# A change to a kernel

A Trainium2 kernel in Tile. Each change is traced through the code before it is run; then its result is given, and at the end why.

## The kernel

This version passes the check below. Parts that the changes do not touch are left out, as marked.

~~~python
import math
from contextlib import ExitStack
import concourse.bass as bass
import concourse.tile as tile
from concourse import mybir
from concourse._compat import with_exitstack
F32 = mybir.dt.float32
BF = mybir.dt.bfloat16
I32 = mybir.dt.int32
AF = mybir.ActivationFunctionType
OP = mybir.AluOpType
AX = mybir.AxisListType
PSUM = bass.MemoryType.PSUM
# ... lines 14 to 16 left out
def slot_caps(n_nodes, n_edges, folded):
    nb = -(-n_nodes // 128)
# ... lines 19 to 25 left out
    for b in range(nb):
# ... lines 27 to 31 left out
def kernel_body(ctx: ExitStack, tc: tile.TileContext, x, src, dst, xe, ea, t_emb,
# ... lines 33 to 36 left out
    ve, ac, pe, po, sy = nc.vector, nc.scalar, nc.tensor, nc.gpsimd, nc.sync
    N, D = x.shape
    E = src.shape[0]
    NB = -(-N // 128)
    NP = NB * 128
    LASTP = N - (NB - 1) * 128
    LB = NB - 1
    FOLD = NP - N if NB >= 12 else 0
    ORDER = [1, LB] + list(range(2, 8)) + [0] + list(range(8, LB)) if FOLD else list(range(NB))
    KB = slot_caps(N, E, FOLD)
    KMAX = max(KB)
    KTOP = KB[0] + 1 if FOLD else round(E / N + 2.8 * math.sqrt(E / N))
    KEYS = max(KTOP - KB[LB] + 1, 4)
    assert KMAX <= 64 and E > 128
    T = -(-E // 128)
    OHT = 26 if T % 26 == 0 else max(k for k in range(1, 27) if T % k == 0)
    EP = E + 128
    KP = -(-N // 256)
    NC = 2 * KP
    NN = 256 * KP
    FAR = NN
    GMAX = -(-KMAX // 4)
    SUMK = sum(KB)
    KOFF = [sum(KB[:b]) for b in range(NB)]
    ctx.enter_context(tc.manual_schedule())
    const = ctx.enter_context(tc.tile_pool(name="const", bufs=1))
# ... lines 63 to 65 left out
    def gather(o, table, idx, bound=None):
        r = po.indirect_dma_start(out=o, out_offset=None, in_=table,
# ... lines 68 to 71 left out
    def scatter(table, idx, i, bound=None, group=None):
        if group and group[-1] is last_dma[0]:
            po.memset(pad1, 0.0)
        r = po.indirect_dma_start(out=table, out_offset=bass.IndirectOffsetOnAxis(ap=idx, axis=0),
# ... lines 76 to 86 left out
    def bc(ap, n, d):
        return ap[:, :, None].to_broadcast([128, n, d])
# ... lines 89 to 92 left out
    cnt_d = dram("cnt", [NN, 1], I32)
    rk_d = dram("rk", [NN, 1], I32)
    xn_d = dram("xn", [NN, 130])
    b1_d = dram("b1t", [NN, 132])
# ... lines 97 to 99 left out
    eat_s = dram("eats", [NP, GMAX * 128], BF)
# ... lines 101 to 106 left out
    ov1_d = dram("ov1", [NP, 128])
# ... lines 108 to 112 left out
    def prs(t):
        return t.rearrange("p (k r) -> p k r" if len(t.shape) == 2 else "p (k r) c -> p k r c", r=2)
    def blk(t, b):
        return t[b * 128:(b + 1) * 128, :]
    def cst(name, shape, dt=F32):
        return const.tile(shape, dt, name=name)
    ident = cst("ident", [128, 128])
    identb = cst("identb", [128, 128], BF)
    ones = cst("ones", [128, 128])
    epsc = cst("epsc", [128, 1])
    iota_j = cst("iota_j", [128, 64])
    iota_b = cst("iota_b", [128, NC])
    pidx = cst("pidx", [128, 1])
    ltri = cst("ltri", [128, 128])
    caps_t = cst("caps", [128, NB])
    degT = cst("degT", [128, NB])
    startT = cst("startT", [128, NB], I32)
    nT = cst("nT", [128, NB], I32)
    nX = cst("nX", [128, 1], I32)
    permF = cst("permF", [128, NB, 3])
    mdegT = cst("mdegT", [128, NB])
    rdegT = cst("rdegT", [128, NB])
    pad1 = cst("pad1", [1, 1])
    idx_all = cst("idx_all", [128, SUMK], I32)
    unsT = cst("unsT", [128, 1])
    cumE = cst("cumE", [128, NB])
    cumI = cst("cumI", [128, NB])
    capE = cst("capE", [128, NB])
    regs = const.tile([1, 4], I32, name="regs")
    setup = ExitStack()
    wrk = setup.enter_context(tc.tile_pool(name="setup", bufs=1))
    hp = setup.enter_context(tc.tile_pool(name="hist", bufs=1))
    ppt = setup.enter_context(tc.tile_pool(name="ppt", bufs=2, space=PSUM))
    NAT0, NAT1 = 4, 8
    npl = setup.enter_context(tc.tile_pool(name="nat", bufs=1))
    npr = setup.enter_context(tc.tile_pool(name="natr", bufs=2))
    srch = ExitStack()
    sp = srch.enter_context(tc.tile_pool(name="srch", bufs=1))
    rp = srch.enter_context(tc.tile_pool(name="recp", bufs=2))
    spp = srch.enter_context(tc.tile_pool(name="srchp", bufs=3, space=PSUM))
    rows1 = (E - 1) // T
    R0 = min(96, rows1 // 32 * 32)
    dstX = hp.tile([128, T + 1], I32, name="dstX")
    dstT = dstX[:, :T]
    ve.memset(dstX[R0:128, E - 127 * T if rows1 == 127 else 0:], float(FAR))
    if rows1:
        sy.dma_start(dstX[:rows1, :], dap(dst, 0, [[T, rows1], [1, T + 1]]))
    for p in range(rows1, -(-E // T)):
        sy.dma_start(dstX[p:p + 1, :min(T + 1, E - p * T)], dap(dst, p * T, [[T, 1], [1, min(T + 1, E - p * T)]]))
    def row_tile(name, n):
        return cst(name, [128, n])
    def load_row(t, ap, n):
        sy.dma_start(t, dap(ap, 0, [[0, 128], [1, n]]))
    w1 = [cst(f"w1{i}", [128, 256]) for i in range(2)]
    wea = [cst(f"wea{i}", [128, 128]) for i in range(2)]
    def load_w1(i, w):
        sy.dma_start(w1[i][:, :128], w[0:128, :])
        sy.dma_start(w1[i][:, 128:], w[128:256, :])
        sy.dma_start(wea[i], dap(w, 256 * 128, [[0, 32], [128, 4], [1, 128]]))
    b1 = [row_tile("b11", 128), row_tile("b12", 128)]
    load_w1(0, c1_w1)
    load_row(b1[0], c1_b1, 128)
    xa = npl.tile([128, NC, 128], F32, name="xa")
    KF = N // 256
    if N < NN:
        po.memset(xa[:, 2 * KF:, :], 0.0)
    for k0, k1 in ((0, KF // 2), (KF // 2, KF)):
        if k1 > k0:
            sy.dma_start(prs(xa[:, 2 * k0:2 * k1, :]), nat(x, k0, k1, 0, 128))
    left = N - 256 * KF
    for r in range(2):
        n = (left + 1 - r) // 2
        if n:
            sy.dma_start(xa[:n, 2 * KF + r, :], dap(x, (256 * KF + r) * 128, [[256, n], [1, 128]]))
    jp = wrk.tile([128, 128], I32, name="jp")
    po.iota(jp, pattern=[[1, 128]], base=0, channel_multiplier=-1)
    po.iota(pidx, pattern=[[0, 1]], base=0, channel_multiplier=1, allow_small_or_imprecise_dtypes=True)
    po.iota(iota_b, pattern=[[1, NC]], base=0, channel_multiplier=0, allow_small_or_imprecise_dtypes=True)
    iota_p = hp.tile([128, 128], F32, name="iota_p")
    po.iota(iota_p, pattern=[[1, 128]], base=0, channel_multiplier=0, allow_small_or_imprecise_dtypes=True)
    iota_pb = hp.tile([128, 128], BF, name="iota_pb")
    po.iota(iota_pb, pattern=[[2, 128]], base=0, channel_multiplier=0, allow_small_or_imprecise_dtypes=True)
    po.iota(iota_j, pattern=[[1, 64]], base=0, channel_multiplier=0, allow_small_or_imprecise_dtypes=True)
    nnat = hp.tile([128, NC], F32, name="nnat")
    po.iota(nnat, pattern=[[256, KP], [1, 2]], base=0, channel_multiplier=2, allow_small_or_imprecise_dtypes=True)
    koff = sp.tile([128, KP], F32, name="koff")
    po.iota(koff, pattern=[[-256, KP]], base=0, channel_multiplier=0, allow_small_or_imprecise_dtypes=True)
    pI = wrk.tile([128, 3], I32, name="pI")
    po.iota(pI[:, 0:1], pattern=[[0, 1]], base=0, channel_multiplier=1)
    d4 = cst("d4", [128, 4])
    po.iota(d4, pattern=[[-32, 4]], base=0, channel_multiplier=1, allow_small_or_imprecise_dtypes=True)
    zi = wrk.tile([128, 5], I32, name="zi")
    po.memset(zi, 0.0)
    sy.dma_start(rec_d[E:E + 128, :], zi)
    z0 = cst("z0", [128, 272])
    po.memset(z0, 0.0)
    po.memset(z0[:, 256:264], -BIG)
    TH = -(-T // 4)
    rparts = []
    for t0 in range(0, T, TH):
        w = min(TH, T - t0)
        sr = rp.tile([128, TH], I32, name="sr", bufs=4)
        er = rp.tile([128, TH, 4], F32, name="er", bufs=4)
        ends = [min(max(E - p * T - t0, 0), w) for p in range(128)]
        nf = sum(1 for e in ends if e == w)
        if nf < 128:
            po.memset(sr, 0.0)
            po.memset(er, 0.0)
        if nf:
            sy.dma_start(sr[:nf, :w], dap(src, t0, [[T, nf], [1, w]]))
            sy.dma_start(er[:nf, :w, :], dap(ea, t0 * 4, [[T * 4, nf], [1, w * 4]]))
        e = ends[nf] if nf < 128 else 0
        if e:
            sy.dma_start(sr[nf:nf + 1, :e], dap(src, nf * T + t0, [[T, 1], [1, e]]))
            sy.dma_start(er[nf:nf + 1, :e, :], dap(ea, (nf * T + t0) * 4, [[T * 4, 1], [1, e * 4]]))
        rparts.append((t0, w, nf, e, sr, er))
    def fill(t, z, b0, nb):
        sy.dma_start(t[b0 * 128:(b0 + nb) * 128, :].rearrange("(b p) c -> p b c", p=128),
                     z[:, None, :].to_broadcast([128, nb, t.shape[1]]))
    def rep_row(name, ap, n):
        t = row_tile(name, n)
        load_row(t, ap, n)
        return t
    cg = [rep_row("cg1", c1_g, 128), rep_row("cg2", c2_g, 128)]
    cbt = [rep_row("cbt1", c1_bt, 128), rep_row("cbt2", c2_bt, 128)]
    def rec_store(k):
        t0, w, nf, e, sr, er = rparts[k]
        rc = rp.tile([128, TH, 5], I32, name="rc")
        ac.copy(rc[:, :w, 0], sr[:, :w])
        ac.copy(rc[:, :w, 1:5].bitcast(F32), er[:, :w, :])
        if nf:
            ac.dma_start(dap(rec_d, t0 * 5, [[T * 5, nf], [1, w * 5]]), rc[:nf, :w, :])
        if e:
            ac.dma_start(dap(rec_d, (nf * T + t0) * 5, [[T * 5, 1], [1, e * 5]]), rc[nf:nf + 1, :e, :])
    ve.tensor_scalar(ident, jp, 0.0, None, op0=OP.is_equal)
    up1 = hp.tile([128, 128], F32, name="up1")
    ve.tensor_scalar(up1, jp, 1.0, None, op0=OP.is_equal)
    dif = sp.tile([128, 128], F32, name="dif")
# ... lines 251 to 256 stand in the diff
    WIN = min(S2 + round(E / N + 6 * math.sqrt(E / N)), E)
    lvI = sp.tile([128, 2, S1], I32, name="lvI")
    heads = dstT.rearrange("p (a b) -> p a b", b=S2)[:, :, 0]
    ve.tensor_scalar(lvI[:, 0], heads, 7, None, op0=OP.arith_shift_right)
    ve.tensor_scalar(lvI[:, 1], heads, 127, None, op0=OP.bitwise_and)
    lv = sp.tile([128, 2, S1], BF, name="lv")
    ve.tensor_copy(lv, lvI)
    rs0 = sp.tile([128, 1], F32, name="rs0")
    ve.tensor_copy(rs0, dstT[:, 0:1])
    rel = sp.tile([128, KP], F32, name="rel")
    ve.tensor_scalar(rel, koff, rs0[:, 0:1], -1.0, op0=OP.add, op1=OP.max)
    relb = sp.tile([128, KP], BF, name="relb")
    ve.tensor_scalar(relb, rel, 256.0, None, op0=OP.min)
    lps = ppt.tile([128, 512], F32, name="tp")
    pe.matmul(lps[:, :2 * S1], lhsT=difb, rhs=lv.rearrange("p a b -> p (a b)"), start=True, stop=True)
    lvd = sp.tile([128, W1], BF, name="lvd")
    ve.memset(lvd[:, 0:1], 1.0)
    ve.tensor_copy(lvd[:, 1:], lps[:, :2 * S1])
    PB = min(512 // W1, -(-KP // 3))
    c2 = sp.tile([128, KP], F32, name="c2")
    cmp_ = sp.tile([128, KP, 128], BF, name="cmp")
    lt2 = sp.tile([128, PB, S1], F32, name="lt2")
    pos = hp.tile([128, KP], F32, name="pos")
    posI = sp.tile([128, KP], I32, name="posI")
    ent = sp.tile([128, KP, WIN], I32, name="ent")
    dst1 = dst.rearrange("(e o) -> e o", o=1)
    evn = prs(nnat)[:, :, 0]
    parts = [(k0, min(PB, KP - k0)) for k0 in range(0, KP, PB)]
    lbq = {}
    def level1(n):
        k0, nk = parts[n]
        ve.tensor_tensor(cmp_[:, k0:k0 + nk, :], slots(iota_pb, nk), bc(relb[:, k0:k0 + nk], nk, 128), OP.is_gt)
# ... lines 289 to 292 left out
    def level2(n):
        k0, nk = parts[n]
        qv = lbq.pop(n)
        l = lt2[:, :nk]
        ve.scalar_tensor_tensor(l, qv[:, :, 1:1 + S1], -128.0, bc(evn[:, k0:k0 + nk], nk, S1),
                                op0=OP.mult, op1=OP.add)
        ve.tensor_tensor(l, qv[:, :, 1 + S1:], l, OP.is_lt)
        ve.tensor_reduce(c2[:, k0:k0 + nk], l, AX.X, OP.add)
        o = pos[:, k0:k0 + nk]
        ve.scalar_tensor_tensor(o, qv[:, :, 0], float(S1), c2[:, k0:k0 + nk], op0=OP.mult, op1=OP.add)
        ve.tensor_scalar(o, o, float(S2), float(-(S1 + 1) * S2), op0=OP.mult, op1=OP.add)
        ve.tensor_scalar(o, o, 0.0, float(E - WIN), op0=OP.max, op1=OP.min)
        ve.tensor_copy(posI[:, k0:k0 + nk], o)
        for k in range(k0, k0 + nk):
            gather(ent[:, k, :], dst1, posI[:, k:k + 1])
    for n in range(len(parts) + 1):
        if n < len(parts):
            level1(n)
        if n:
            level2(n - 1)
    ik = hp.tile([128, KEYS, NC], BF, name="ik")
    po.iota(ik, pattern=[[1, KEYS], [0, NC]], base=0, channel_multiplier=0,
            allow_small_or_imprecise_dtypes=True)
    for b in range(NB):
        po.memset(caps_t[:, b:b + 1], float(KB[b]))
    if FOLD:
        po.memset(caps_t[:FOLD, 0:1], float(KB[0] + KB[LB]))
    lb = hp.tile([128, NC + 2], F32, name="lb")
    ve.memset(lb[:, NC:], float(E))
# ... lines 322 to 334 stand in the diff
    def center(t, n=128):
        m = cmt[:, :n // 16]
# ... lines 337 to 346 stand in the diff
        ve.bn_stats(bst[:, b, :], xa[:, b, :])
    for b in range(NC):
        ve.bn_aggr(bag[:, b, :], bst[:, b, :])
    neg = npl.tile([128, NC], F32, name="neg")
    ve.tensor_scalar(neg, bag[:, :, 0], -1.0, None, op0=OP.mult)
# ... lines 352 to 357 stand in the diff
    grps = [(b0, min(GR, NC - b0)) for b0 in range(0, NC, GR)]
    hts = {}
# ... lines 360 to 367 stand in the diff
        hts[k] = ht
# ... lines 369 to 375 stand in the diff
                      start=True, stop=True)
        for j in range(nb):
            ac.activation(ab[:, j, :], aps[:, j * 128:(j + 1) * 128], AF.Copy, scale=std[:, b0 + j:b0 + j + 1])
        for r in range(2):
            sy.dma_start(nat(b1_d, b0 // 2, (b0 + nb) // 2, 0, 128)[:, :, r], prs(ab[:, :nb, :])[:, :, r])
    ve.reciprocal(std, std)
    ve.tensor_copy(nrm[:, :, 0], std)
# ... lines 383 to 398 stand in the diff
    ve.tensor_scalar(pI[:, 2:3], pI[:, 2:3], 7, None, op0=OP.bitwise_and)
    pF = wrk.tile([128, 3], F32, name="pF")
    ve.tensor_copy(pF, pI)
    cge = wrk.tile([128, 2], F32, name="cge")
    ve.tensor_scalar(cge[:, 0:1], pF[:, 2:3], 2.5, -3.0, op0=OP.is_gt, op1=OP.mult)
    ve.tensor_scalar(cge[:, 1:2], pF[:, 2:3], 5.5, -3.0, op0=OP.is_gt, op1=OP.mult)
    ve.tensor_tensor(pF[:, 2:3], pF[:, 2:3], cge[:, 0:1], OP.add)
    ve.tensor_tensor(pF[:, 2:3], pF[:, 2:3], cge[:, 1:2], OP.add)
    pm3 = cst("pm3", [128, 3])
    ve.tensor_tensor(pm3, iota_j[:, :3], pF[:, 2:3].to_broadcast([128, 3]), OP.is_equal)
    im4 = cst("im4", [128, 4])
    ve.tensor_tensor(im4, iota_j[:, :4], pF[:, 1:2].to_broadcast([128, 4]), OP.is_equal)
    def part_rows(pool, o, w, n):
        r = pool.tile([128, 128], F32, name="prr")
        s = pool.tile([128, 128], F32, name="prs")
        ve.tensor_copy(r[:, :n], w)
        for k in range(3):
            h = pool.tile([128, 128], BF, name="prh")
            ve.tensor_copy(h[:, :n], r[:, :n])
            if k == 0:
                ve.tensor_scalar(s[:, :n], h[:, :n], pm3[:, 0:1], None, op0=OP.mult)
            else:
                ve.scalar_tensor_tensor(s[:, :n], h[:, :n], pm3[:, k:k + 1], s[:, :n], op0=OP.mult, op1=OP.add)
            ve.tensor_tensor(r[:, :n], r[:, :n], h[:, :n], OP.subtract)
        ve.tensor_tensor(o, bc(im4, 4, n), slots(s[:, :n], 4), OP.mult)
    wb = [cst("wb0", [128, 4, 128], BF), cst("wb1", [128, 4, 128], BF)]
    ewb = cst("ewb", [128, 4, 8], BF)
    center(wea[0])
    part_rows(wrk, wb[0], wea[0], 128)
# ... lines 428 to 440 left out
    def weights(pool, pp):
# ... lines 442 to 446 left out
        load_row(b1[1], c2_b1, 128)
# ... lines 448 to 465 left out
        yield
        for t, n in ((w2[0], 128), (b2[0], 128), (w1[1], 256), (b1[1], 128)):
            center(t, n)
# ... lines 469 to 471 left out
        ve.tensor_copy(tb, bc(tsil, 4, 128))
        yield
        tps = pp.tile([128, 512], F32, name="tp", bufs=3)
        for a in range(4):
            pe.matmul(tps[:, :128], lhsT=tb[:, a, :], rhs=tmw[:, a, :], start=(a == 0), stop=(a == 3))
        ve.tensor_tensor(trow, trow, tps[:, :128], OP.add)
        yield
        for t in (wea[1], w2[1], b2[1]):
            center(t)
        yield
        part_rows(pool, wb[1], wea[1], 128)
        yield
        part_rows(pool, ewb, ewr, 8)
        center(oww)
        center(obr)
        yield
        ve.tensor_scalar(qkvw[:, :128], qkvw[:, :128], 0.25, None, op0=OP.mult)
        ve.tensor_scalar(qkvb[:, :128], qkvb[:, :128], 0.25, None, op0=OP.mult)
        hm = pool.tile([128, 4], F32, name="hm")
        ve.tensor_scalar(hm, d4, 0.0, None, op0=OP.is_ge)
        ve.scalar_tensor_tensor(hm, d4, 31.5, hm, op0=OP.is_lt, op1=OP.mult)
        ve.tensor_tensor(hm, hm, aecol.to_broadcast([128, 4]), OP.mult)
        yield
        for i in range(3):
            tps = pp.tile([128, 512], F32, name="tp", bufs=3)
            pe.transpose(tps[:, :128], wl[:, i, :], ident)
            ac.copy(wsd[:, i * 128:(i + 1) * 128] if i < 2 else wed[:, :128], tps[:, :128])
            yield
        tps = pp.tile([128, 512], F32, name="tp", bufs=3)
# ... lines 501 to 508 stand in the diff
    un2 = hp.tile([128, 1], F32, name="un2")
    ve.tensor_reduce(un2, bad, AX.X, OP.max)
    ups = ppt.tile([128, 512], F32, name="tp")
    pe.matmul(ups[:, :1], lhsT=ones, rhs=un1, start=True, stop=False)
    pe.matmul(ups[:, :1], lhsT=ones, rhs=un2, start=False, stop=True)
    ve.tensor_scalar(unsT, ups[:, :1], 0.5, None, op0=OP.is_gt)
    ve.tensor_scalar(regs[0:1, 0:1], unsT[0:1, :], float(T), None, op0=OP.mult)
    ve.tensor_scalar(regs[0:1, 1:2], unsT[0:1, :], float(S2), None, op0=OP.mult)
    ve.tensor_scalar(ltri, jp, 0.0, None, op0=OP.is_gt)
    if FOLD:
        shm = hp.tile([128, 128], F32, name="shm")
        ve.tensor_scalar(shm, jp, float(LASTP), None, op0=OP.is_equal)
        lane = hp.tile([128, 3], F32, name="lane")
        ve.tensor_scalar(lane[:, 0:1], pidx, float(LASTP), None, op0=OP.is_ge)
        ve.tensor_scalar(lane[:, 1:2], lane[:, 0:1], -1.0, 1.0, op0=OP.mult, op1=OP.add)
        ve.tensor_scalar(lane[:, 2:3], lane[:, 0:1], float(KB[0]), None, op0=OP.mult)
    zb = hp.tile([128, NB], F32, name="zb")
    ve.memset(zb, 0.0)
    dn1 = hp.tile([128, 128], F32, name="dn1")
    ve.tensor_scalar(dn1, jp, -1.0, None, op0=OP.is_equal)
    wrp = hp.tile([128, 128], F32, name="wrp")
    ve.tensor_scalar(wrp, jp, 127.0, None, op0=OP.is_equal)
    linb = hp.tile([128, 128], BF, name="linb")
    ve.tensor_scalar(linb, jp, 0.0, None, op0=OP.is_le)
    ve.tensor_scalar(identb, jp, 0.0, None, op0=OP.is_equal)
    KC = min(512 // NC, KEYS)
    zk = hp.tile([128, KC * NC], F32, name="zk")
    ve.memset(zk, 0.0)
    padk = hp.tile([128, NC], F32, name="padk")
    ve.tensor_scalar(padk, nnat, N - 0.5, 2.0 * KEYS, op0=OP.is_gt, op1=OP.mult)
    padr = hp.tile([128, NC], F32, name="padr")
    ve.scalar_tensor_tensor(padr, nnat, N - 0.5, nnat, op0=OP.is_gt, op1=OP.mult)
    srch.close()
    n_uns = nc.values_load(regs[0:1, 0:1], min_val=0, max_val=T)
    n_cnt = nc.values_load(regs[0:1, 1:2], min_val=0, max_val=S2)
    ctr = cst("ctr", [128, 1])
    degc = hp.tile([128, NC], F32, name="degc")
    ve.memset(degc, 0.0)
    with tc.For_i(0, n_cnt) as ci:
        with tc.tile_pool(name="oh", bufs=1) as ohp, tc.tile_pool(name="ohps", bufs=1, space=PSUM) as ohps:
            dc = ohp.tile([128, OHT], I32, name="dc")
            ve.tensor_copy(dc, dstT[:, bass.ds(ci * OHT, OHT)])
            lo = ohp.tile([128, OHT], I32, name="lo")
            od = ohp.tile([128, OHT], I32, name="od")
            hi = ohp.tile([128, OHT], I32, name="hi")
            ve.tensor_scalar(lo, dc, 1, None, op0=OP.arith_shift_right)
            ve.tensor_scalar(lo, lo, 127, None, op0=OP.bitwise_and)
            ve.tensor_scalar(od, dc, 1, None, op0=OP.bitwise_and)
            ve.tensor_scalar(hi, dc, 8, None, op0=OP.arith_shift_right)
            lof = ohp.tile([128, OHT], F32, name="lof")
            odf = ohp.tile([128, OHT], F32, name="odf")
            hif = ohp.tile([128, OHT], F32, name="hif")
            ve.tensor_copy(lof, lo)
            ve.tensor_copy(odf, od)
            ve.tensor_copy(hif, hi)
            ve.scalar_tensor_tensor(hif, hif, 2.0, odf, op0=OP.mult, op1=OP.add)
            ol = ohp.tile([128, OHT, 128], BF, name="ol")
            oh = ohp.tile([128, OHT, NC], BF, name="ohh")
            ve.tensor_tensor(ol, bc(lof, OHT, 128), slots(iota_p, OHT), OP.is_equal)
            ve.tensor_tensor(oh, bc(hif, OHT, NC), slots(iota_b, OHT), OP.is_equal)
            dps = ohps.tile([128, NC], F32, name="dps")
# ... lines 570 to 579 stand in the diff
    pe.matmul(nps[:, :KP], lhsT=wrp, rhs=lbE[:, 1:], start=False, stop=True)
    deg = hp.tile([128, NC], F32, name="deg")
    lbv, degv, degcv = prs(lb[:, :NC]), prs(deg), prs(degc)
    ve.tensor_tensor(degv[:, :, 0], lbv[:, :, 1], lbv[:, :, 0], OP.subtract)
    ve.tensor_tensor(degv[:, :, 1], nps[:, :KP], lbv[:, :, 1], OP.subtract)
    dd = hp.tile([128, NC], F32, name="dd")
    ve.tensor_tensor(dd, degc, deg, OP.subtract)
    ve.scalar_tensor_tensor(deg, dd, unsT[:, 0:1], deg, op0=OP.mult, op1=OP.add)
    key = hp.tile([128, NC], F32, name="key")
    ve.tensor_scalar(key, deg, -1.0, float(KTOP), op0=OP.mult, op1=OP.add)
    keyb = hp.tile([128, NC], BF, name="keyb")
    ve.scalar_tensor_tensor(keyb, key, float(KEYS - 1), padk, op0=OP.min, op1=OP.max)
    rk = setup.enter_context(tc.tile_pool(name="rank", bufs=1))
    spr = setup.enter_context(tc.tile_pool(name="rankp", bufs=3, space=PSUM))
    ko = rk.tile([128, KEYS, NC], BF, name="ko")
    ve.tensor_tensor(ko, slots(keyb, KEYS), ik, OP.is_equal)
    si = rk.tile([128, KEYS, NC], F32, name="si")
    sif = si.rearrange("p a b -> p (a b)")
    kcs = [(c0, min(c0 + KC, KEYS)) for c0 in range(0, KEYS, KC)]
    def keysum(c0, c1, w):
        q = spr.tile([128, 512], F32, name="ks")
        pe.matmul(q[:, :(c1 - c0) * NC].rearrange("p (a b) -> p a b", b=NC), lhsT=w, rhs=ko[:, c0:c1, :],
                  start=True, stop=True)
        return q[:, :(c1 - c0) * NC]
    qs = [keysum(c0, c1, onesb) for c0, c1 in kcs]
    nat_steps(NAT0, NAT1)
    cd2 = hp.tile([128, KP], F32, name="cd2")
    ve.tensor_tensor(cd2, degcv[:, :, 0], degcv[:, :, 1], OP.add)
    pps = ppt.tile([128, 512], F32, name="tp")
    pe.matmul(pps[:, :KP], lhsT=ltri, rhs=cd2, start=True, stop=True)
    bef = hp.tile([128, KP], F32, name="bef")
    ac.copy(bef, pps[:, :KP])
    tps = ppt.tile([128, 512], F32, name="ap")
    pe.matmul(tps[:, :KP], lhsT=ones, rhs=cd2, start=True, stop=True)
    tot = hp.tile([128, KP], F32, name="tot")
    ac.copy(tot, tps[:, :KP])
    for q, (c0, c1) in zip(qs, kcs):
        f0, n = c0 * NC, (c1 - c0) * NC
        ve.tensor_tensor_scan(sif[:, f0:f0 + n], q, zk[:, :n], 0.0 if c0 == 0 else sif[:, f0 - 1:f0], OP.add, OP.add)
    for c0, c1 in kcs:
        q = keysum(c0, c1, linb)
# ... lines 621 to 626 stand in the diff
    rki = rk.tile([128, NC], I32, name="rki")
    ve.tensor_tensor(rki, rkf, padr, OP.add)
    rk4 = rk.tile([128, NC, 4], I32, name="rk4")
    po.tensor_copy(rk4, bc(rki, NC, 4))
    for r in range(2):
        sy.dma_start(nat(b1_d, 0, KP, 128, 132)[:, :, r].bitcast(I32), prs(rk4)[:, :, r])
    sy.dma_start(rk_d.rearrange("(k p r) o -> p k (r o)", p=128, r=2), prs(rki))
    rlI = rk.tile([128, 2, NC], I32, name="rlI")
    ve.tensor_scalar(rlI[:, 0], rki, 127, None, op0=OP.bitwise_and)
    ve.tensor_scalar(rlI[:, 1], rki, 7, None, op0=OP.arith_shift_right)
    rl = rk.tile([128, 2, NC], F32, name="rl")
    ve.tensor_copy(rl, rlI)
    vals = hp.tile([128, NC, 3], F32, name="vals")
    sc = hp.tile([128, NC], F32, name="scn")
    scv = prs(sc)
    run = hp.tile([128, KP], F32, name="run")
    ve.tensor_tensor_scan(run, tot, zb[:, :KP], 0.0, OP.add, OP.add)
    ve.tensor_tensor(run, run, tot, OP.subtract)
    ve.tensor_tensor(scv[:, :, 0], run, bef, OP.add)
    ve.tensor_tensor(scv[:, :, 1], scv[:, :, 0], degcv[:, :, 0], OP.add)
    ve.tensor_tensor(sc, sc, lb[:, :NC], OP.subtract)
    ve.scalar_tensor_tensor(sc, sc, unsT[:, 0:1], lb[:, :NC], op0=OP.mult, op1=OP.add)
    ve.tensor_copy(vals[:, :, 0], nnat)
    ve.tensor_copy(vals[:, :, 1], sc)
    ve.tensor_copy(vals[:, :, 2], deg)
    stI = hp.tile([128, NC], I32, name="stI")
    ve.tensor_copy(stI, sc)
    sy.dma_start(cnt_d.rearrange("(k p r) o -> p k (r o)", p=128, r=2), prs(stI))
    pmp = setup.enter_context(tc.tile_pool(name="pmp", bufs=1, space=PSUM))
    pps = pmp.tile([128, NB, 3], F32, name="pmps")
    olr = setup.enter_context(tc.tile_pool(name="olr", bufs=3))
    for b0, b1_ in [(0, 2)] + [(b, min(b + 8, NC)) for b in range(2, NC, 8)]:
        nb = b1_ - b0
        oh = olr.tile([128, 8, NB], F32, name="oh")
        ve.tensor_tensor(oh[:, :nb], bc(rl[:, 1, b0:b1_], nb, NB), slots(iota_b[:, :NB], nb), OP.is_equal)
        ov = olr.tile([128, 8, NB, 3], F32, name="ov")
        for z in (1, 2):
            po.tensor_tensor(ov[:, :nb, :, z], oh[:, :nb], bc(vals[:, b0:b1_, z], nb, NB), OP.mult)
        for b in range(b0, b1_):
            ac.activation(ov[:, b - b0, :, 0], oh[:, b - b0, :], AF.Copy, scale=vals[:, b, 0:1])
        ol = olr.tile([128, 8, 128], F32, name="ol")
        ve.tensor_tensor(ol[:, :nb], bc(rl[:, 0, b0:b1_], nb, 128), slots(iota_p, nb), OP.is_equal)
        for b in range(b0, b1_):
            pe.matmul(pps.rearrange("p a b -> p (a b)"), lhsT=ol[:, b - b0, :],
                      rhs=ov[:, b - b0].rearrange("p a b -> p (a b)"), start=(b == 0), stop=(b == NC - 1))
# ... lines 672 to 675 left out
    dl = hp.tile([128, NB], F32, name="dl")
    ve.tensor_tensor(dl, degT, caps_t, OP.subtract)
    dps = ppt.tile([128, 512], F32, name="tp")
    pe.transpose(dps[:NB, :128], dl, ident)
    mxd = hp.tile([128, 1], F32, name="mxd")
    ve.memset(mxd, 0.0)
    ve.tensor_reduce(mxd[:NB, :], dps[:NB, :128], AX.X, OP.max)
# ... lines 683 to 685 left out
    pe.matmul(ops_[:, :NB], lhsT=mxb, rhs=ident[:, :NB], start=True, stop=True)
    ovn = hp.tile([128, NB], F32, name="ovn")
    ve.tensor_scalar(ovn, ops_[:, :NB], 0.0, None, op0=OP.max)
    ve.tensor_tensor_scan(cumI, ovn, zb, 0.0, OP.add, OP.add)
    ve.tensor_copy(regs[0:1, 2:3], cumI[0:1, NB - 1:NB])
    ve.tensor_tensor(cumE, cumI, ovn, OP.subtract)
    ve.tensor_tensor(capE, caps_t, cumE, OP.subtract)
    if FOLD:
# ... lines 694 to 699 left out
        ve.tensor_tensor(fv[:, 2:3], fps[:, 2:3], lane[:, 2:3], OP.subtract)
# ... lines 701 to 704 left out
    ve.tensor_scalar(mdegT, degT, 1.0, None, op0=OP.min)
    ve.tensor_scalar(rdegT, degT, 1.0, None, op0=OP.max)
    ve.reciprocal(rdegT, rdegT)
    setup.close()
    n_over = nc.values_load(regs[0:1, 2:3], min_val=0, max_val=E)
    ve.memset(ctr, 0.0)
    with tc.For_i(0, n_uns):
        with tc.tile_pool(name="us", bufs=1) as up, tc.tile_pool(name="usp", bufs=1, space=PSUM) as upp:
# ... lines 713 to 740 left out
            ve.tensor_reduce(tot_, eq, AX.X, OP.add)
            after = up.tile([128, 1], F32, name="after")
            ve.tensor_tensor(t1, eq, ltri, OP.mult)
            ve.tensor_reduce(after, t1, AX.X, OP.add)
# ... lines 745 to 747 left out
            ve.tensor_tensor(bef, tot_, after, OP.subtract)
# ... lines 749 to 759 left out
            ve.tensor_scalar(after, after, 0.5, 1.0e7, op0=OP.is_gt, op1=OP.mult)
# ... lines 761 to 767 left out
            scatter(cnt_d, wi, nwi, bound=NN - 1)
    def ov_unit(up):
        ge = up.tile([128, NB], F32, name="ge")
        lt = up.tile([128, NB], F32, name="lt")
        ve.tensor_scalar(ge, cumE, ctr[:, 0:1], None, op0=OP.is_le)
        ve.tensor_scalar(lt, cumI, ctr[:, 0:1], None, op0=OP.is_gt)
        ve.tensor_tensor(ge, ge, lt, OP.mult)
        rb = up.tile([128, 1], F32, name="rb")
        ve.tensor_tensor(lt, ge, iota_b[:, :NB], OP.mult)
        ve.tensor_reduce(rb, lt, AX.X, OP.add)
# ... lines 778 to 780 left out
        ve.tensor_reduce(jj, lt, AX.X, OP.add)
# ... lines 782 to 784 left out
        pa = up.tile([128, NB, 3], F32, name="pa")
        ve.tensor_tensor(pa, permF, bc(ge, NB, 3), OP.mult)
        pf = up.tile([128, 3], F32, name="pf")
        ve.tensor_reduce(pf, pa.rearrange("p b c -> p c b"), AX.X, OP.add)
# ... lines 789 to 801 left out
        ve.tensor_scalar(ctr, ctr, 1.0, None, op0=OP.add)
# ... lines 803 to 817 left out
    def ov_loop(body):
        ve.memset(ctr, 0.0)
        with tc.For_i(0, n_over):
            with tc.tile_pool(name="ou", bufs=1) as up, tc.tile_pool(name="oup", bufs=1, space=PSUM) as upp:
                body(up, upp)
    def gn_rstd(up, g, w, name):
# ... lines 824 to 826 left out
        ve.tensor_reduce(v, g16(sq), AX.X, OP.add)
        ac.activation(v, v, AF.Sqrt, scale=1.0 / 16.0, bias=epsc)
# ... lines 829 to 831 left out
    def ov_conv(i, btab, ov):
        def body(up, upp):
            ri, pr, si_, rr, mk, nmk = ov_unit(up)
            a = up.tile([128, 128], F32, name="oa")
            if i == 0:
                xg = up.tile([128, 130], F32, name="oxg")
                gather(xg, xn_d, pr[:, 0:1])
                h = up.tile([128, 128], F32, name="oh0")
                ac.activation(h, xg[:, :128], AF.Relu, scale=xg[:, 128:129], bias=xg[:, 129:130])
# ... lines 841 to 845 left out
                pe.matmul(ap_, lhsT=hs, rhs=w1[0][:, :128], start=True, stop=True)
                ve.tensor_tensor(a, ap_, b1[0], OP.add)
# ... lines 848 to 859 left out
            ve.tensor_tensor(g16(g), g16(g), bc(r, 8, 16), OP.mult)
# ... lines 861 to 866 left out
    def merge(up, lg, mk, nmk, o_m, o_s, h, nm):
# ... lines 868 to 871 left out
        ve.tensor_tensor(co, o_m, mn, OP.subtract)
        ac.activation(co, co, AF.Exp)
        pw = up.tile([128, h], F32, name=nm + "pw")
        ve.tensor_tensor(pw, lg, mn, OP.subtract)
# ... lines 876 to 883 left out
    def accum(up, o, v, co, pw, h, nm):
        t = up.tile([128, 128], F32, name=nm + "t")
        ve.tensor_tensor(hd(o, h), hd(o, h), bc(co, h, 128 // h), OP.mult)
        ve.tensor_tensor(hd(t, h), hd(v, h), bc(pw, h, 128 // h), OP.mult)
        ve.tensor_tensor(o, o, t, OP.add)
    def ov_attn():
        def body(up, upp):
# ... lines 891 to 902 left out
            ve.tensor_reduce(lg, g16(q), AX.X, OP.add)
# ... lines 904 to 910 left out
        ve.scalar_tensor_tensor(t, t, 0.2, t, op0=OP.mult, op1=OP.max)
# ... lines 912 to 944 left out
    def run_pass(fetch, gath, pre, first, mid, block, second, summed, final, ahead, extra=None):
# ... lines 946 to 951 left out
        def fetch_to(n):
            while fetched[0] < min(n, NB - 1):
                fetched[0] += 1
                preps.append(fetch(ORDER[fetched[0]]))
                next(preps[-1])
# ... lines 957 to 960 left out
        def step(gens, turn=True):
            for g in list(gens):
# ... lines 963 to 966 left out
                try:
                    state[g] = next(g)
# ... lines 969 to 973 left out
        def turned():
            for g in [g for g in fins if state.get(g) == TURN]:
                state[g] = next(g)
# ... lines 977 to 993 left out
        for t, (b, i, k0, k1, last) in enumerate(chunks):
# ... lines 995 to 1007 left out
            for _ in range(-(-len(pend) // left)):
# ... lines 1009 to 1046 left out
    def runs(k0, k1, n, m=None):
# ... lines 1048 to 1055 left out
    def group_norm(pool, m, g, bt, nm, rstd=None):
        r = rstd if rstd is not None else gn_rstd(pool, m, 128, nm)
        ve.tensor_tensor(g16(m), g16(m), bc(r, 8, 16), OP.mult)
        ve.tensor_tensor(m, m, g, OP.mult)
        ve.tensor_tensor(m, m, bt, OP.add)
    def conv_pass(i, btab, ov):
        with tc.tile_pool(name=f"cb{i}", bufs=5) as cb, \
                tc.tile_pool(name=f"cg{i}", bufs=17) as cgp, tc.tile_pool(name=f"cs{i}", bufs=4) as cs, \
                tc.tile_pool(name=f"cp{i}", bufs=2, space=PSUM) as cp:
# ... lines 1065 to 1067 left out
            def fetch(b):
# ... lines 1069 to 1071 left out
                et = cb.tile([128, GMAX * 128], BF, name="et")
# ... lines 1073 to 1076 left out
                if i == 0:
                    for t, c0 in ((ov2_d, 0), (ov3_d, 128), (ov4_d, 0)):
                        fill(t, z0[:, c0:c0 + t.shape[1]], b, 1)
# ... lines 1080 to 1082 left out
                    gather(xg, xn_d, nX if FOLD and b == LB else nT[:, b:b + 1])
                    sy.dma_start(blk(x_s, b), xg[:, :128])
                    yield
                    ac.copy(idx_all[:, KOFF[b]:KOFF[b] + K], rt[:, :K, 0])
                    h = cb.tile([128, 128], F32, name="h0")
                    ac.activation(h, xg[:, :128], AF.Relu, scale=xg[:, 128:129], bias=xg[:, 129:130])
                    sy.dma_start(blk(h0_s, b), h)
                    e = rt[:, :K4, 1:5].bitcast(F32)
                    es = cb.tile([128, GMAX * 4, 8, 4], BF, name="es", bufs=2)
# ... lines 1092 to 1094 left out
                    ve.tensor_tensor(rv, e, es[:, :K4, 0, :], OP.subtract)
                    ve.tensor_copy(es[:, :K4, 3, :], rv)
                    ve.tensor_tensor(rv, rv, es[:, :K4, 3, :], OP.subtract)
# ... lines 1098 to 1102 left out
                    yield
# ... lines 1104 to 1108 left out
                    for g0 in range(0, G, 8):
                        g1 = min(G, g0 + 8)
                        tp = cp.tile([128, 512], F32, name="tp", bufs=3)
                        tb = tp.bitcast(BF)
# ... lines 1113 to 1116 left out
                        yield
                    tp = cp.tile([128, 512], F32, name="tp", bufs=3)
                    pe.matmul(tp[:, :128], lhsT=ht, rhs=w1[0][:, :128], start=True, stop=True)
                    a = cb.tile([128, 128], F32, name="a1")
                    ve.tensor_tensor(a, tp[:, :128], b1[0], OP.add)
                    S["a"] = a
                    yield
                    sy.dma_start(blk(eat_s, b)[:, :128 * G], et[:, :128 * G])
                else:
# ... lines 1126 to 1130 left out
                    yield
# ... lines 1132 to 1160 left out
            def mid(b, c, k0, k1):
# ... lines 1162 to 1165 left out
                ve.tensor_reduce(S["var"][:, k0 * 8:k1 * 8],
                                 S["sq"][:, :w].rearrange("p w (a b) -> p (w a) b", b=16), AX.X, OP.add)
            def block0(b):
                v = st[b]["var"][:, :KB[b] * 8]
                ac.activation(v, v, AF.Sqrt, scale=1.0 / 16.0, bias=epsc)
# ... lines 1171 to 1173 left out
            def second(b, c, k0, k1, last):
# ... lines 1175 to 1180 left out
                en = po if spare(b, c) else ve
# ... lines 1182 to 1196 left out
            def final(b):
# ... lines 1198 to 1204 left out
                ac.activation(m, b2[i], AF.Copy, scale=mdegT[:, b:b + 1])
                if FOLD and b == LB:
                    yield
                    p0 = cp.tile([128, 512], F32, name="tp", bufs=3)
                    pe.transpose(p0[:, :128], at, ident)
                    yield HOLD
# ... lines 1211 to 1213 left out
                yield
                p1 = cp.tile([128, 512], F32, name="tp", bufs=3)
                pe.matmul(p1[:, :128], lhsT=at, rhs=w2[i], start=True, stop=True)
                yield HOLD
# ... lines 1218 to 1220 left out
                yield
                v = cs.tile([128, 8], F32, name="fv")
                ve.tensor_reduce(v, g16(sq), AX.X, OP.add)
                yield TURN
                ac.activation(v, v, AF.Sqrt, scale=1.0 / 16.0, bias=epsc)
                yield
# ... lines 1227 to 1229 left out
                yield
# ... lines 1231 to 1233 left out
                yield HOLD
                ht = cs.tile([128, 128], F32, name="fht")
                ac.copy(ht, p2[:, :128])
                yield
                p3 = cp.tile([128, 512], F32, name="tp", bufs=3)
                if i == 0:
                    pe.matmul(p3[:, :256], lhsT=ht, rhs=w1[1], start=True, stop=True)
                    yield HOLD
                    ab = cs.tile([128, 256], F32, name="fab")
                    ve.tensor_tensor(ab[:, :128], p3[:, :128], b1[1], OP.add)
                    ac.copy(ab[:, 128:], p3[:, 128:256])
                    sy.dma_start(blk(a2_s, b), ab[:, :128])
                    sy.dma_start(blk(b2_d, b), ab[:, 128:])
                else:
                    sy.dma_start(blk(h2_s, b), m)
                    pe.matmul(p3[:, :384], lhsT=ht, rhs=qkvw, start=True, stop=True)
                    yield HOLD
                    ab = cs.tile([128, 384], F32, name="fab")
                    ve.tensor_tensor(ab, p3[:, :384], qkvb, OP.add)
                    sy.dma_start(blk(q_s, b), ab[:, :128])
                    sy.dma_start(blk(kv_d, b), ab[:, 128:])
            run_pass(fetch, gath, pre, first, mid, (block0, block1), second, summed, final, 4,
                     weights(cs, cp) if i == 0 else None)
    def soft_a(pool, L, P, n, K, H, ov_m, nm, kept_m=None):
        ve.tensor_copy(L[:, :, K, :], ov_m)
        mx = pool.tile([128, n, H], F32, name=nm + "mx")
        ve.tensor_reduce(mx, L.rearrange("p n k h -> p n h k"), AX.X, OP.max)
        if kept_m is not None:
            ve.tensor_copy(kept_m, mx)
        for z in range(n):
            ve.tensor_tensor(L[:, z], L[:, z], mx[:, z, None, :].to_broadcast([128, K + 1, H]), OP.subtract)
        ac.activation(P, L, AF.Exp)
    def soft_b(pool, P, n, K, H, kmask, ov_s, nm, kept_s=None):
        for z in range(n):
            ve.tensor_tensor(P[:, z, :K, :], P[:, z, :K, :], bc(kmask[z], K, H), OP.mult)
        s = pool.tile([128, n, H], F32, name=nm + "s")
        ve.tensor_reduce(s, P[:, :, :K, :].rearrange("p n k h -> p n h k"), AX.X, OP.add)
# ... lines 1271 to 1281 left out
    def attn_pass():
        with tc.tile_pool(name="ab", bufs=5) as cb, tc.tile_pool(name="ag", bufs=13) as cgp, \
                tc.tile_pool(name="as", bufs=4) as cs, tc.tile_pool(name="ap", bufs=2, space=PSUM) as cp:
            st = {}
            def fetch(b):
                K = KB[b]
                G = -(-K // 4)
                et = cb.tile([128, GMAX * 128], BF, name="et", bufs=3)
# ... lines 1290 to 1297 left out
                yield
# ... lines 1299 to 1306 left out
                yield
# ... lines 1308 to 1312 left out
            def pre(b, c, k0, k1):
                pass
            def first(b, c, k0, k1):
# ... lines 1316 to 1323 left out
                ve.tensor_reduce(S["L"][:, k0 * 8:k1 * 8],
                                 t[:, :w].rearrange("p w (a b) -> p (w a) b", b=16), AX.X, OP.add)
            def mid(b, c, k0, k1):
                pass
            def view(S, n, K):
                return S[n][:, :(K + 1) * 8].rearrange("p (n k h) -> p n k h", n=1, h=8)
            def block0(b):
# ... lines 1331 to 1337 left out
                ve.tensor_tensor(L[:, 0, :K, :], L[:, 0, :K, :], bc(S["mk"][:, :K], K, 8), OP.mult)
                ve.tensor_tensor(L[:, 0, :K, :], L[:, 0, :K, :], bc(nm[:, :K], K, 8), OP.add)
# ... lines 1340 to 1343 left out
            def block1(b):
# ... lines 1345 to 1350 left out
                ve.tensor_tensor(g16(t), g16(S["ov"][:, :128]), bc(P[:, 0, K, :], 8, 16), OP.mult)
# ... lines 1352 to 1371 left out
            def final(b):
# ... lines 1373 to 1379 left out
                if "keep" in S:
                    yield
                    p0 = cp.tile([128, 512], F32, name="tp")
                    pe.transpose(p0[:, :128], at, ident)
                    yield HOLD
                    kt = S["keep"]
                    ve.tensor_tensor(g16(kt[:, :128]), g16(p0[:, :128]), bc(kt[:, 136:144], 8, 16), OP.mult)
                    keep(ov3_d, kt)
                yield
                p1 = cp.tile([128, 512], F32, name="tp")
                pe.matmul(p1[:, :128], lhsT=at, rhs=oww, start=True, stop=True)
                yield
# ... lines 1392 to 1395 left out
                yield
                v = cs.tile([128, 8], F32, name="fv")
                ve.tensor_reduce(v, g16(sq), AX.X, OP.add)
                ac.activation(v, v, AF.Sqrt, scale=1.0 / 16.0, bias=epsc)
                yield
# ... lines 1401 to 1408 left out
                ac.activation(sm[:, 2:3], sm[:, 1:2], AF.Sqrt, bias=epsc)
                yield
# ... lines 1411 to 1413 left out
                ac.activation(h4, m, AF.Relu, scale=sm[:, 2:3], bias=sm[:, 3:4])
                yield
# ... lines 1416 to 1419 left out
                yield
                p3 = cp.tile([128, 512], F32, name="tp")
                pe.matmul(p3[:, :256], lhsT=ht, rhs=wsd, start=True, stop=True)
                yield
# ... lines 1424 to 1430 left out
                ve.tensor_reduce(hs[:, 128:], hd(t[:, 0], 4), AX.X, OP.add)
                ve.tensor_reduce(xd[:, 128:], hd(t[:, 1], 4), AX.X, OP.add)
# ... lines 1433 to 1435 left out
    def l1_pass(xtab):
        with tc.tile_pool(name="lb", bufs=4) as cb, tc.tile_pool(name="lx", bufs=2) as cx, \
                tc.tile_pool(name="lg", bufs=11) as cgp, \
                tc.tile_pool(name="ls", bufs=2) as cs, tc.tile_pool(name="lp", bufs=2, space=PSUM) as cp:
            st = {}
            grp = []
            def fetch(b):
# ... lines 1443 to 1450 left out
                ve.tensor_tensor(sf[:, 2:3], sf[:, 0:1], sf[:, 1:2], OP.subtract)
# ... lines 1452 to 1463 left out
                yield
# ... lines 1465 to 1495 left out
                    hp_ = cp.tile([128, 3, 132], F32, name="hp", bufs=3)
# ... lines 1497 to 1510 left out
            def block0(b):
# ... lines 1512 to 1516 left out
                for z in range(2):
                    leaky(L[:, z, :K, :])
                    ve.tensor_tensor(L[:, z, :K, :], L[:, z, :K, :], bc(S["mk"][:, z, :K], K, 4), OP.mult)
                    ve.tensor_tensor(L[:, z, :K, :], L[:, z, :K, :], bc(nm[:, z, :K], K, 4), OP.add)
# ... lines 1521 to 1523 left out
            def block1(b):
# ... lines 1525 to 1532 left out
                for z in range(2):
                    ve.tensor_tensor(hd(t[:, z], 4), hd(S["ov"][:, z * 128:(z + 1) * 128], 4),
                                     bc(P[:, z, K, :], 4, 32), OP.mult)
# ... lines 1536 to 1557 left out
            def final(b):
# ... lines 1559 to 1561 left out
                if "keep" in S:
                    kt = S["keep"]
                    ve.tensor_tensor(o, o, S["acc2"][:, :128], OP.add)
                    for z, a in enumerate((S["acc"], S["acc2"])):
                        k = kt[:, z * 128:(z + 1) * 128]
                        ve.tensor_tensor(k, a[:, :128], S["t"][:, z], OP.add)
                        ve.tensor_tensor(hd(k, 4), hd(k, 4), bc(kt[:, 264 + 4 * z:268 + 4 * z], 4, 32), OP.mult)
                    keep(ov4_d, kt)
                scatter(out, nT[:, b:b + 1], o, bound=N - 1, group=grp)
                yield
            run_pass(fetch, gath, pre, first, mid, (block0, block1), second, summed, final, 2)
    ov_conv(0, b1_d, ov1_d)
    conv_pass(0, b1_d, ov1_d)
# ... lines 1575 to 1608 left out
~~~

## The check

Each version is built for the chip and then run in the instruction-level simulator with its race detector on. The run must end, and the outputs must be finite and agree with the reference within bounds. A version can fail by a data race, a semaphore race, a deadlock, NaN or inf, wrong values, a read of memory that it has not written, or a refusal by the build. The simulator fills memory that was never written with NaN and refuses most reads of bytes that still belong to an earlier tile. Tile gives a tile its slot at its first write; tiles of one tag take their slots in the order in which the code first writes them, while other ready work may be reordered; a deadlock over slots is found when the kernel is built. The race detector takes semaphore waits and drains, with what follows from them, as order. Queue order serves between TensorE's matmuls and transposes, except in the row-tile case below; on another engine it does not order a compute instruction's write after an earlier compute instruction's read, whatever the distance. It also counts as data races, when nothing orders them, two engines on one PSUM bank and 32-partition quadrant, reads included; two matmuls from different row tiles of one tiling mode into one bank and quadrant; and two Pool instructions in which different Q7 cores both read or both write the same 16 partitions, the cores being counted from each operand's start partition. A wait on an engine's compute instruction covers its earlier compute instructions. Most reads of SBUF or PSUM bytes last written under another tensor's name are refused, padding included.

## Change 1, to the kernel above

~~~diff
--- before.py
+++ after.py
@@ -251,6 +251,11 @@
     ve.tensor_tensor(dif, ident, up1, OP.subtract)
     difb = sp.tile([128, 128], BF, name="difb")
     ve.tensor_copy(difb, dif)
+    uns = sp.tile([128, T], BF, name="uns")
+    po.tensor_tensor(uns, dstT, dstX[:, 1:], OP.is_gt)
+    unj = sp.tile([128, T], BF, name="unj")
+    un1 = hp.tile([128, 1], F32, name="un1")
+    ac.activation(unj, uns, AF.Copy, accum_out=un1)
     S1 = OHT
     S2 = T // S1
     W1 = 1 + 2 * S1
@@ -322,13 +327,18 @@
     cnt3 = hp.tile([128, NC], F32, name="cnt3")
     X3 = 4
     lt3 = sp.tile([128, X3, 2, WIN], F32, name="lt3")
+    KA = KP // 2
+    half = hp.tile([128, NC], F32, name="half")
+    ve.tensor_scalar(half, nnat, -1.0, 0.5, op0=OP.mult, op1=OP.add)
+    for k in range(2 * KA):
+        sg = sp.tile([128, WIN], BF, name="sg", bufs=2)
+        ac.activation(sg, ent[:, k // 2, :], AF.Sign, bias=half[:, k:k + 1], accum_out=cnt3[:, k:k + 1])
     def level3(k0):
         k1 = min(k0 + X3, KP)
         n = k1 - k0
         ve.tensor_tensor(lt3[:, :n], ent[:, k0:k1, None, :].to_broadcast([128, n, 2, WIN]),
                          prs(nnat)[:, k0:k1, :, None].to_broadcast([128, n, 2, WIN]), OP.is_lt)
         ve.tensor_reduce(prs(cnt3)[:, k0:k1], lt3[:, :n], AX.X, OP.add)
-        ve.tensor_tensor(prs(lb[:, :NC])[:, k0:k1], prs(cnt3)[:, k0:k1], bc(pos[:, k0:k1], n, 2), OP.add)
     ve.memset(ones, 1.0)
     ve.memset(epsc, 1e-5)
     cmt = cst("cmt", [128, 16])
@@ -337,10 +347,6 @@
         ve.tensor_reduce(m, g16(t), AX.X, OP.add)
         ve.tensor_scalar(m, m, 1.0 / 16.0, None, op0=OP.mult)
         ve.tensor_tensor(g16(t), g16(t), bc(m, n // 16, 16), OP.subtract)
-    center(w1[0], 256)
-    center(b1[0])
-    for k in range(len(rparts)):
-        rec_store(k)
     bst = npl.tile([128, NC, 6], F32, name="bst")
     bag = npl.tile([128, NC, 2], F32, name="bag")
     for b in range(NC):
@@ -352,6 +358,8 @@
     std = npl.tile([128, NC], F32, name="std")
     nrm = npl.tile([128, NC, 2], F32, name="nrm")
     ac.activation(std, bag[:, :, 1], AF.Sqrt, bias=epsc)
+    center(w1[0], 256)
+    center(b1[0])
     onesb = hp.tile([128, 128], BF, name="onesb")
     ve.memset(onesb, 1.0)
     GR = 4
@@ -360,8 +368,10 @@
     def nat_in(k):
         b0, nb = grps[k]
         tps = ppt.tile([128, 512], F32, name="tp")
+        if k < NAT0:
+            for b in range(b0, b0 + nb):
+                ac.activation(xa[:, b, :], xa[:, b, :], AF.Identity, bias=neg[:, b:b + 1])
         for b in range(b0, b0 + nb):
-            ac.activation(xa[:, b, :], xa[:, b, :], AF.Identity, bias=neg[:, b:b + 1])
             pe.transpose(tps[:, (b - b0) * 128:(b - b0 + 1) * 128], xa[:, b, :], ident)
         ht = npr.tile([128, 512], F32, name="ht")
         ac.activation(ht[:, :nb * 128], tps[:, :nb * 128], AF.Relu)
@@ -369,7 +379,7 @@
     def nat_out(k):
         b0, nb = grps[k]
         ht = hts.pop(k)
-        ab = npr.tile([128, GR, 128], F32, name="ab")
+        ab = npr.tile([128, GR, 128], F32, name="ab", bufs=4)
         aps = ppt.tile([128, 512], F32, name="ap")
         for j in range(nb):
             pe.matmul(aps[:, j * 128:(j + 1) * 128], lhsT=ht[:, j * 128:(j + 1) * 128], rhs=w1[0][:, 128:],
@@ -383,16 +393,15 @@
     ve.tensor_tensor(nrm[:, :, 1], neg, std, OP.mult)
     for r in range(2):
         sy.dma_start(nat(xn_d, 0, KP, 128, 130)[:, :, r], prs(nrm)[:, :, r])
-    uns = sp.tile([128, T], BF, name="uns")
-    ve.tensor_tensor(uns, dstT, dstX[:, 1:], OP.is_gt)
-    un1 = hp.tile([128, 1], F32, name="un1")
-    ve.tensor_reduce(un1, uns, AX.X, OP.max)
     def nat_steps(k0, k1):
         for k in range(k0, min(k1, len(grps) + 1)):
             if k < len(grps):
                 nat_in(k)
             if k:
                 nat_out(k - 1)
+            if k > NAT0:
+                for _ in range(2):
+                    next(cps, None)
     nat_steps(0, NAT0)
     ve.tensor_scalar(pI[:, 1:2], pI[:, 0:1], 5, None, op0=OP.arith_shift_right)
     ve.tensor_scalar(pI[:, 2:3], pI[:, 0:1], 2, None, op0=OP.arith_shift_right)
@@ -501,8 +510,10 @@
         pe.matmul(tps[:, :4], lhsT=wl[:, 2, :], rhs=hm, start=True, stop=True)
         ac.copy(wed[:, 128:], tps[:, :4])
         yield
-    for k in range(0, KP, X3):
+    for k in range(KA, KP, X3):
         level3(k)
+    ve.tensor_scalar(cnt3[:, :2 * KA], cnt3[:, :2 * KA], -0.5, 0.5 * WIN, op0=OP.mult, op1=OP.add)
+    ve.tensor_tensor(prs(lb[:, :NC]), prs(cnt3), bc(pos, KP, 2), OP.add)
     bad = hp.tile([128, KP], F32, name="bad")
     ve.tensor_scalar(bad, prs(cnt3)[:, :, 1], WIN - 0.5, None, op0=OP.is_gt)
     ve.scalar_tensor_tensor(bad, pos, float(E - WIN), bad, op0=OP.is_lt, op1=OP.mult)
@@ -570,10 +581,20 @@
             for t in range(OHT):
                 pe.matmul(dps, lhsT=ol[:, t, :], rhs=oh[:, t, :], start=(t == 0), stop=(t == OHT - 1))
             ve.tensor_tensor(degc, degc, dps, OP.add)
-    sy.dma_start(xn_d[:N, 0:128], x)
-    for n in range(N, NN, 128):
-        sy.dma_start(xn_d[n:min(n + 128, NN), 0:128], z0[:min(128, NN - n), :128])
-    fill(ov1_d, z0[:, :128], 0, NB)
+    for b0, nb in grps[NAT0:]:
+        po.tensor_tensor(xa[:, b0:b0 + nb, :], xa[:, b0:b0 + nb, :], bc(neg[:, b0:b0 + nb], nb, 128), OP.add)
+    def copies():
+        XR = 1024
+        for n in range(0, N, XR):
+            sy.dma_start(xn_d[n:min(n + XR, N), 0:128], x[n:min(n + XR, N), :])
+            if n == 0:
+                for m in range(N, NN, 128):
+                    sy.dma_start(xn_d[m:min(m + 128, NN), 0:128], z0[:min(128, NN - m), :128])
+            yield
+        for b in range(0, NB, 8):
+            fill(ov1_d, z0[:, :128], b, min(8, NB - b))
+            yield
+    cps = copies()
     lbE = lb.rearrange("p (k r) -> p k r", r=2)[:, :, 0]
     nps = ppt.tile([128, 512], F32, name="tp")
     pe.matmul(nps[:, :KP], lhsT=dn1, rhs=lbE[:, :KP], start=True, stop=False)
@@ -621,6 +642,10 @@
         f0, n = c0 * NC, (c1 - c0) * NC
         ve.tensor_tensor(sif[:, f0:f0 + n], sif[:, f0:f0 + n], q, OP.subtract)
     nat_steps(NAT1, len(grps) + 1)
+    for _ in cps:
+        pass
+    for k in range(len(rparts)):
+        rec_store(k)
     ve.tensor_tensor(si, si, ko, OP.mult)
     rkf = rk.tile([128, NC], F32, name="rkf")
     ve.tensor_reduce(rkf, si.rearrange("p k b -> p b k"), AX.X, OP.add)
~~~

### Trace

1. The hunks in the diff's order.
- Hunk 1: `uns` is compared on Pool; `unj` (pool `sp`) and `un1` (pool `hp`) come from an ACT Copy with `accum_out`.
- Hunk 2: adds `KA`, `half` (`hp`) and a Sign loop with tag `sg` in `sp`, bufs=2, filling `cnt3[:, :2*KA]`; `level3` loses its `lb` write.
- Hunk 3: removes `center(w1[0], 256)`, `center(b1[0])` and the `rec_store` loop from their old place.
- Hunk 4: the two centers return after `std`.
- Hunk 5: `nat_in` adds the negative mean on ACT only for `k < NAT0`.
- Hunk 6: tag `ab` in `npr` goes to bufs=4.
- Hunk 7: the old `uns`/`un1` lines go; `nat_steps` pulls from `cps`.
- Hunk 8: `level3` starts at `KA`; a conversion of `cnt3` and one `lb` write are added.
- Hunk 9: Pool adds `neg` to the later groups of `xa`; the `xn_d` and `ov1_d` copies become a generator.
- Hunk 10: drains `cps`, then runs `rec_store(k)` for each of `rparts`.

2. Does `un1` keep its meaning? Before, it was the maximum of a 0/1 row; now it is the sum of that row. Its consumer adds over partitions and tests `ups[:, :1], 0.5 ... is_gt`. Any non-zero sum exceeds 0.5, so the flag agrees. `un1` lies in `hp`, which outlives `srch`, and it is written by the activation before the matmul. `dstX` has its memset and loads earlier. The two inputs and the output are SBUF, which Pool may reach. The Trainium skill does not say whether a Pool comparison of int32 into bf16 is refused.

3. Is the Sign count right? `half` is `0.5 - nnat`, so Sign sees `ent - nnat + 0.5`, never zero for integers: -1 where `ent < nnat`, else +1. With c smaller entries the sum is `WIN - 2c`, and `-0.5*sum + 0.5*WIN` gives c.
- Columns: `k=0` uses `ent[:, 0]` and node column 0; `k=1` uses `ent[:, 0]` and column 1; the last, `2*KA-1`, uses `ent[:, KA-1]`. This matches `nnat` with pattern `[[256, KP], [1, 2]]`, whose column 2k+r is pair k.
- `level3` from `KA` covers pairs KA to KP-1, the last trip clipped by `min(k0 + X3, KP)`. The conversion touches only `[:2*KA]`, so both halves hold counts before the `lb` add.
- `lb[:, NC:]` still has its memset, and `bad` reads `cnt3` after the conversion. The values hold.
- The accumulator output is fp32 although `sg` is bf16, so the sum itself is not low precision.

4. Centers: `cmt` is made before `center` is called, and the first matmul on `w1[0]` is in `nat_out`, called from `nat_steps(0, NAT0)`, after the moved lines. Closed there.

5. Does each group of `xa` get its mean removed once?
- Trips k=0..3 take the ACT branch.
- Groups 4 and up are in `grps[NAT0:]`, added once on Pool before `nat_steps(NAT0, NAT1)`; `nat_in(4)` then skips the ACT add. The broadcast of `neg` is per column, as the bias was.
- `bn_stats` reads `xa` earlier, and Tile tracks that read against the Pool write.

No doubling and no omission.

6. Is `cps` bound before use? `nat_steps(0, NAT0)` runs k=0..3, where `k > NAT0` is false, so the name is not looked up. The call with 4..7 comes after `cps = copies()`. Pulls happen at 5, 6, 7 and later, and `for _ in cps` drains the rest. The row slices of `x` reach N by steps of 1024 with a `min`; the pad rows N..NN are sent in the first piece; `fill` covers blocks to NB. All bytes are still written before the passes that gather them.

7. Growth: `ab` gains two slots of 4*128*4 = 2048 bytes, 4 KiB a partition. The total cannot be formed, since shapes are not printed. Four slots only loosen the rotation.

8. Where do the tiles of `rec_store` live at its new place? Its body reads `t0, w, nf, e, sr, er = rparts[k]` and takes `rc = rp.tile([128, TH, 5], I32, name="rc")`. `sr`, `er` and `rc` all come from `rp`, and `rp = srch.enter_context(tc.tile_pool(name="recp", bufs=2))`. So the pool belongs to the ExitStack `srch`, not to `setup`.

Order of the calls in the new code:
- `level3`, `bad`, the regs, then `padr`;
- `srch.close()`, a printed line that no hunk changes;
- `values_load`, the counting loop, the degrees;
- `rk = setup.enter_context(tc.tile_pool(name="rank", bufs=1))` and `spr`;
- `nat_steps(NAT1, ...)`, the drain of `cps`;
- `rec_store(k)`.

For k=0 the function would request `rc` from a pool whose context has already exited, then copy from `sr` and `er`, whose pool has been given back. In the passing code the loop ran before the close. Does a line reopen `rp` or move it to `setup`? None of the printed hunks touches that definition, and later code does not rebind it. The finding stands: the first `rec_store` allocates from, and reads, a closed pool.

9. How would that show? Three forms are conceivable.
- The builder refuses `rp.tile` on a released pool, or the access to `sr`, while tracing; this comes before any simulation.
- If it let the call through, `rank` and the `oh` pool were opened after the close and may reuse the bytes of `sr` and `er`. In that form the ACT copy might read bytes last written under another tile, which the simulator refuses.
- If the close instead awaited the last reader of `sr`, `ko` would wait for `rec_store`. That sits on ACT behind `ac.copy(bef, ...)`, whose input follows `ko` on the Vector queue: a cycle.

The Trainium skill does not say which check the builder makes. A request to a closed pool is met at trace time, so it is the earliest candidate.

10. Weighing. The Sign count, the moved centers, the split mean subtraction and the generator all close. The certain fault is the moved `rec_store`: its pool `rp` ends at `srch.close()`, well before the new call. It holds on every schedule, because the order is that of the Python calls. The forecast is a refusal by the build on the use of the closed pool, with a read of another tile's bytes next and a slot deadlock after that.

Verdict before the run: the build refuses it (chance of passing: 4 in 100).

### Result

The version was refused by the build.

~~~text
AssertionError: tensor_tensor on nc.gpsimd: is_gt with in0 dt.int32, in1 dt.int32 and out dt.bfloat16 has no Pool-engine datapath: with a floating-point out the Pool engine runs only pow, or add, subtract and mult on floating-point inputs (neuron-cc: NCC_IBIR766 "the Pool engine only supports pow/add/subtract/mult for float TensorTensor", or NCC_IXCG966 / NCC_IXCG083 when in0 is a 32- or 64-bit integer); use nc.vector.tensor_tensor
  line 1631, in kernel: kernel_body(tc, *args)
  line 255, in kernel_body: po.tensor_tensor(uns, dstT, dstX[:, 1:], OP.is_gt)
~~~

## Trying a fix

The message refuses `po.tensor_tensor(uns, dstT, dstX[:, 1:], OP.is_gt)`, its line 255, reached from the kernel call at its line 1631. Both inputs are int32 slices of `dstX`, while `uns` is BF; with a floating-point output Pool's `tensor_tensor` has no `is_gt`. Hunk 1 set this off by moving the comparison from Vector to Pool. Returning this one comparison to Vector suffices; the sum stays on the Scalar engine. The same build would next meet the slip of steps 8 to 10: `sr`, `er` and `rc` belong to `rp`, in `srch`, but `rec_store` runs after `srch.close()`. Those calls belong before the close. Keeping `rp` alive through the ranking would also order them properly, but would add its bytes to `rank` and `olr`, whose total cannot be formed.

~~~diff
--- before.py
+++ after.py
@@ -253,5 +253,5 @@
     ve.tensor_copy(difb, dif)
     uns = sp.tile([128, T], BF, name="uns")
-    po.tensor_tensor(uns, dstT, dstX[:, 1:], OP.is_gt)
+    ve.tensor_tensor(uns, dstT, dstX[:, 1:], OP.is_gt)
     unj = sp.tile([128, T], BF, name="unj")
     un1 = hp.tile([128, 1], F32, name="un1")
@@ -550,4 +550,6 @@
     padr = hp.tile([128, NC], F32, name="padr")
     ve.scalar_tensor_tensor(padr, nnat, N - 0.5, nnat, op0=OP.is_gt, op1=OP.mult)
+    for k in range(len(rparts)):
+        rec_store(k)
     srch.close()
     n_uns = nc.values_load(regs[0:1, 0:1], min_val=0, max_val=T)
@@ -645,6 +647,4 @@
     for _ in cps:
         pass
-    for k in range(len(rparts)):
-        rec_store(k)
     ve.tensor_tensor(si, si, ko, OP.mult)
     rkf = rk.tile([128, NC], F32, name="rkf")
~~~

The Vector comparison uses the operands and output types that the passing kernel used, and every `rec_store` now runs while `rp` is open, still after the search work. The Scalar queue waits only for earlier gathers and loads, so no cycle appears. Remaining risks are the space total with `unj`, `sg`, `half` and the wider `ab`, and an unseen refusal of Sign on int32 or of an accumulator form. These weigh less than the two mended faults. Chance of passing: 80 in 100.

The patched version passed the check.

The pass confirms that the patch cures the refusal while keeping the Scalar engine's sum; the patched version was not run on a chip. It gives up the comparison on Pool, and `rec_store` no longer follows `nat_steps(NAT1, len(grps) + 1)`. The return of the `rec_store` calls was not tested alone, so "The same build would next meet the slip" was not borne out by a run. "waits only for earlier gathers and loads" is false: `unj` waits for the Vector comparison, and the Sign loop for `half`, also written on Vector.

## Why change 1 failed

The rule comes from the message: a Pool `tensor_tensor` is judged by its operator together with the dtypes of its inputs and output. Before the change the Vector engine ran this comparison, so that rule never applied. Separately, a tile may be requested from a pool only while that pool is open; the old place of `rec_store`, ahead of `srch.close()`, kept to that. How a breach would have shown was not run.

On a chip. The build refuses this version, so no program exists and nothing reaches a chip.

The trace in hindsight. The forecast of a refusal by the build was right by a wrong cause: step 8's closed pool was not what the build reported. Step 2 had the deciding line before it, checked only that Pool may reach the operands, and left the dtypes open.

Step 10 is false in "The forecast is a refusal by the build on the use of the closed pool": the Pool comparison stands far earlier in the body and stops the trace first.

The patched version lacks step 8's hazard, since its `rec_store` calls stand before `srch.close()`. It keeps the Sign count, the moved centers, the split mean and the generator, so steps 3 to 6 agree with the pass. Step 7 left its total open for unprinted shapes; the patched version fits.

To carry over. When a call moves past a pool's close, check which pool its tiles belong to.
